# A change to a kernel

A Trainium2 kernel in raw Bass. Each change is traced through the code before it is run; then its result is given, and at the end why.

## The inputs

The reference program's inputs, by name, type and shape:

~~~text
x: int32 [64, 256]
L0_tok_embed_weight: float32 [68, 128]
L0_attn_attention_weights: float32 [128, 128]
L0_ffn_router_w: float32 [128, 8]
L0_ffn_w1: float32 [8, 128, 512]
L0_ffn_b1: float32 [8, 512]
L0_ffn_w2: float32 [8, 512, 128]
L0_ffn_b2: float32 [8, 128]
L0_ffn_gamma: float32 [8, 128]
L0_ffn_beta: float32 [8, 128]
L1_attn_W_in: float32 [644, 128]
L1_attn_conv_w: float32 [384, 1, 4]
L1_attn_conv_b: float32 [384]
L1_attn_A_log: float32 [4]
L1_attn_dt_bias: float32 [4]
L1_attn_D: float32 [4]
L1_attn_norm_w: float32 [256]
L1_attn_W_out: float32 [128, 256]
L1_ffn_W1: float32 [128, 128]
L1_ffn_b1: float32 [128]
L1_ffn_W2: float32 [128, 128]
L1_ffn_b2: float32 [128]
~~~

## The kernel

This version passes the check below. Parts that the changes do not touch are left out, as marked.

~~~python
from contextlib import ExitStack
import concourse.bass as bass
from concourse import mybir
F32 = mybir.dt.float32
F32R = mybir.dt.float32r
U8 = mybir.dt.uint8
I32 = mybir.dt.int32
U32 = mybir.dt.uint32
ALU = mybir.AluOpType
ACT = mybir.ActivationFunctionType
AX = mybir.AxisListType
P = 128
BANK = 512
EPS_LN = 1e-5
EPS_FFN = 1e-6
EPS_RMS = 1e-5
def lm_tower(nc, x, emb, attn_w, router_w, w1, b1, w2, b2, gamma, beta,
             W_in, conv_w, conv_b, A_log, dt_bias, Dskip, norm_w, W_out,
             tri_w1, tri_b1, tri_w2, tri_b2, out):
    B, T = x.shape
    V, D = emb.shape
    E, _, F = w1.shape
    FT = F // P
    CONV, _, TAPS = conv_w.shape
    H = A_log.shape[0]
    DI = norm_w.shape[0]
    HD = DI // H
    NS = (CONV - DI) // 2
    CB = CONV // P
    ND = 4 * H
    RR = B * V
    N2 = 2 * P
    NI = RR // N2
    NTILE = RR // P
    CH = T // P
    NCH = B * CH
    TOPK = 2
    NX = (TOPK * RR + E * (N2 - 1)) // N2
    NSL = 2 * NX
    W12 = 2 * F + FT
    W3 = F + 3 * D
    NK = RR // N2
    assert D == P and CH == 2 and RR % N2 == 0 and V < P and F % P == 0 and RR * TOPK < 1 << 20
    ctx = ExitStack()
    with ctx:
        def sb(name, shape, dt=F32):
            return ctx.enter_context(nc.sbuf_tensor(name, shape, dt))
        def sem(name):
            return ctx.enter_context(nc.semaphore(name))
        bank = [ctx.enter_context(nc.psum_tensor(f"bank{i}", [P, BANK], F32)) for i in range(8)]
        REGION = 16384 + 1920
        early = ExitStack()
        x_hi, x_lo = (early.enter_context(nc.sbuf_tensor(n, [P, 2, N2], F32R, side="right")) for n in ("x_hi", "x_lo"))
        up_w = early.enter_context(nc.sbuf_tensor("up_w", [P, 4, W12], F32R, side="right"))
        down_w = early.enter_context(nc.sbuf_tensor("down_w", [P, 4, W3], F32, side="right"))
        region = [early.enter_context(nc.sbuf_tensor("early", [P, REGION - 4 * N2 - 4 * (W12 + W3)], F32, side="right"))]
        xrow_r = up_w[:, :, 0:2 * D].rearrange("p q (j d) -> p q j d", j=2)
        place = [0]
        def phase():
            place[0] = 0
        def take(shape, dt=F32):
            size = 1
            for s in shape[1:]:
                size *= s
            view = region[0][0:shape[0], place[0]:place[0] + size]
            place[0] += size
            assert place[0] <= region[0].shape[1], place[0]
            if dt != F32:
                view = view.bitcast(dt)
            if len(shape) > 2:
                axes = "abcd"[:len(shape) - 1]
                view = view.rearrange(f"p ({' '.join(axes)}) -> p {' '.join(axes)}",
                                      **dict(zip(axes[1:], shape[2:])))
            return view
        ident = sb("ident", [P, P])
        upper = sb("upper", [P, P])
        later = sb("later", [P, P])
        later_r = ctx.enter_context(nc.sbuf_tensor("later_r", [P, P], F32R))
        mean_w = sb("mean_w", [P, P])
        vocab = sb("vocab", [V, 1])
        experts8 = sb("experts8", [P, E])
        rev8 = sb("rev8", [P, E])
        half_pow = sb("half_pow", [P, 1])
        eps_ln = sb("eps_ln", [P, 1])
        eps_ffn = sb("eps_ffn", [P, 1])
        onehot = sb("onehot", [V, B, T], U8)
        hT = sb("hT", [P, RR])
        xT = sb("xT", [P, RR])
        arena = sb("arena", [P, NCH * P])
        up_t = arena[:, 0:E * W12].rearrange("p (e w) -> p e w", e=E)
        down_t = arena[:, E * W12:E * (W12 + W3)].rearrange("p (e w) -> p e w", e=E)
        RAW = E * W12
        tok_r = x_hi[0:B, 0, :]
        sel_r = x_hi[0:B, 1, 0:B]
        h3 = arena[:, :]
        region_first = region[0]
        region[0] = xT
        phase()
        emb_sb = take([V, D])
        attn_sb = take([D, D])
        router_sb = sb("router_sb", [D, E])
        b1_rows = take([E * FT, P])
        NZX = 2 * DI + 2 * NS
        win_rows = take([P, NZX // P, D])
        windt_rows = take([H, D])
        win_T = sb("win_T", [D, NZX])
        windt_T = sb("windt_T", [D, H])
# ... lines 108 to 113 left out
        upper_r = ctx.enter_context(nc.sbuf_tensor("upper_r", [P, P], F32R))
        dt_all = ctx.enter_context(nc.sbuf_tensor("dt_all", [V, B, ND], F32R))
# ... lines 116 to 124 left out
        trib2_bc = sb("trib2_bc", [P, P])
        counts = sb("counts", [V, B])
        rden = sb("rden", [V, B])
        lne = take([V, D])
        lneT = take([D, V])
        projT = take([D, V])
        tanh_s = take([V, V])
        expT = take([V, V])
        stat = sb("stat", [P, 16])
        GA = 4
        weighted = take([V, 2, GA, D])
        embc = take([V, D])
        ssq = take([V, 4, GA])
        sdv_h = take([V, 4, GA])
        rstd_h = take([V, 4, GA])
        spare = down_w[0:V, :, :].rearrange("v q w -> v (q w)")[:, 0:7 * GA * D].rearrange("v (q j d) -> v q j d", q=7, j=GA)
        h1rows, crows = spare[:, 0:4], spare[:, 4:7]
        tok_i = take([B, T], I32)
        region[0] = region_first
        phase()
        logits = take([P, NK * 2, E])
        top_v = take([P, TOPK, NTILE])
        first = take([P, TOPK, NTILE])
        score = take([P, 2, NTILE, E])
        gdiff = take([P, NTILE])
        gexp = take([P, NTILE])
        pick = take([P, TOPK, NTILE, E])
        pos = take([P, TOPK, 3, NTILE])
        kept = place[0]
        w1_sb = take([P, E, F])
        csq = take([V, 2, GA, D])
        xrows = take([V, 4, GA, D])
        unused = csq.rearrange("v s j d -> v (s j d)").rearrange("v (n t) -> v n t", t=T)
        count_tile = take([P, NX])
        count_lo = take([P, P])
        count_hi = take([P, NSL])
        row_id = take([P, NTILE])
        place[0] = kept
        mask, placed, prod = (take([P, NTILE, E]) for _ in range(3))
        total, cum, carry = (take([P, E, NTILE]) for _ in range(3))
        tiles_more = take([P, E, RR // N2])
        tiles_of = take([P, 4, E])
        tile_past = take([P, NX, E - 1])
        tile_e = take([P, NX])
        HOT = 8
        lo_hot = [x.rearrange("p s n -> p (s n)").rearrange("p (q w) -> p q w", w=P) for x in (x_hi, x_lo)]
        hi_hot = take([P, HOT, NSL])
        hi_row = up_w[:, 0, 0:HOT * NSL].rearrange("p (q w) -> p q w", w=NSL)
        count256 = sb("count256", [P, RR // N2])
        gates = sb("gates", [P, NTILE, TOPK])
        pos_u = sb("pos_u", [P, TOPK, NTILE], U32)
        slot_row = sb("slot_row", [P, NSL], U32)
        tile_ei = sb("tile_ei", [P, NX], I32)
        xd = nc.dram_tensor("xd", [RR, D], F32, kind="Internal").ap()
        hd = nc.dram_tensor("hd", [RR, D], F32, kind="Internal").ap()
        sd = nc.dram_tensor("sd", [RR, 3 * D], F32, kind="Internal").ap()
        yd = nc.dram_tensor("yd", [NX * N2, D], F32, kind="Internal").ap()
# ... lines 182 to 186 left out
        yrow = take([P, 4, 2, D])
        hid = take([P, 2, FT, N2])
        bns = take([P, 2, 2, 6])
        agg = take([P, 2, 2, 2])
        sdv = take([P, 2, 2])
        rsd = take([P, 2, 2])
        place[0] = NTILE * D
        yg = take([P, 4, TOPK, D])
        x2 = take([P, 2, D])
# ... lines 196 to 201 left out
        def rounded(name, shape):
            return ctx.enter_context(nc.sbuf_tensor(name, shape, F32R, side="right"))
# ... lines 204 to 208 left out
        LATE = REGION - 4 * T - 12 * D - 2 * CH * ND - 2 * CH * H * P
        region[0] = ctx.enter_context(nc.sbuf_tensor("late", [P, LATE], F32, side="right"))
# ... lines 211 to 243 left out
        TD = 4
        phase()
        NT = NCH // TD
# ... lines 247 to 259 left out
        S = {n: sem(n) for n in names}
        class Chain:
            def __init__(self, eng, name):
                self.eng, self.sem, self.base, self.n = eng, S[name], 0, 0
            def start(self, base):
                self.base, self.n = base, 0
            def link(self, ins):
                self.n += 1
                ins.then_inc(self.sem, 1)
                self.eng.wait_ge(self.sem, self.base + self.n)
        def bc_rows(ap, n):
            return ap.unsqueeze(0).to_broadcast([n] + list(ap.shape))
        def turn(m, r, lag):
            return m + (r - lag) // 4
        def rolling(eng, step, count, body, depth, first=0):
            first = max(first, -(-depth // body))
            full = count // body
            for k in range(first * body):
                step(k // body, k % body, lambda lag: k >= lag)
            with eng.Fori(first, full) as m:
                for r in range(body):
                    step(m, r, lambda lag: True)
            for k in range(full * body, count + depth):
                step(k // body, k % body, lambda lag: k - lag < count)
        def wait_past(eng, name, value):
            if not (isinstance(value, int) and value <= 0):
                eng.wait_ge(S[name], value)
        def held(eng, value):
            return value if isinstance(value, int) else eng.snap(value)
        TAPS_LEFT = TAPS - 1
        COUNT_DVE = B // 2 - 12
        COUNT_ACT = range(COUNT_DVE)
        N_ATT, N_ROUT, N_FFN = 2, 13 + CH + CB, 3 + E
        ROWS_BEFORE = [32 * (B // GA // 4) for q in range(4)]
        ROWS_STORED = [ROWS_BEFORE[q] + 32 * ((NTILE + 3 - q) // 4) for q in range(4)]
        block = ctx.enter_context(nc.Block())
        @block.sync
        def _(sp):
            sp.dma_start(tok_i, x).then_inc(S["tok_ld"], 16)
            att = [(emb_sb[:, :], emb), (attn_sb[:, :], attn_w)]
            for dst, src in att:
                sp.dma_start(dst, src).then_inc(S["ld_att"], 16)
            sp.dma_start(w1_sb, w1.rearrange("e d f -> d e f")).then_inc(S["ld_w1"], 16)
            rout = [(router_sb[:, :], router_w), (b1_rows[:, :], b1.rearrange("e (c p) -> (e c) p", p=P)),
                    (win_rows[:, :, :], W_in[0:NZX, :].rearrange("(c p) d -> p c d", p=P)),
                    (windt_rows[:, :], W_in[NZX:NZX + H, :]),
                    (wout_rows[:, :], W_out), (tri1_rows[:, :], tri_w1), (tri2_rows[:, :], tri_w2),
                    (normw_rows, norm_w.rearrange("(c p) -> c p", p=P)),
                    (tap_col[:, :, :], conv_w.rearrange("(c p) o k -> p c (o k)", p=P)),
                    (alog_bc[:, :], bc_rows(A_log, P)), (dtb_bc[:, :], bc_rows(dt_bias, V)),
                    (trib1_col[:, :], tri_b1.unsqueeze(1)), (trib2_bc[:, :], bc_rows(tri_b2, P))]
            rout += [(d_bc[:, c, :], bc_rows(Dskip, P)) for c in range(CH)]
            rout += [(bias_col[:, c:c + 1], conv_b[c * P:(c + 1) * P].unsqueeze(1)) for c in range(CB)]
            for dst, src in rout:
                sp.dma_start(dst, src).then_inc(S["ld_rout"], 16)
            for n, src in enumerate((b2, gamma, beta)):
                sp.dma_start(down_t[:, :, F + n * D:F + (n + 1) * D], bc_rows(src, P)).then_inc(S["ld_ffn"], 16)
            for e in range(E):
                sp.dma_start(down_t[:, e, 0:F].rearrange("p (c d) -> p c d", d=D),
                             w2[e].rearrange("(c p) d -> p c d", p=P)).then_inc(S["ld_ffn"], 16)
            for k in range(B // GA + 1):
                q, p = k % 4, (k - 1) % 4
                if k < B // GA:
                    sp.wait_ge(S["at_h"], k + 1)
                    sp.dma_start(hd.rearrange("(b v) d -> v b d", v=V)[:, k * GA:(k + 1) * GA, :], h1rows[:, q]).then_inc(S[f"row_st{q}"], 16)
                if k >= 1:
                    sp.wait_ge(S["at_x"], k)
                    sp.dma_start(xd.rearrange("(b v) d -> v b d", v=V)[:, (k - 1) * GA:k * GA, :], xrows[:, p]).then_inc(S[f"row_st{p}"], 16)
            def expert_weights(m, r, k):
                e = sp.value_load(tile_ei[0:1, bass.ds(k, 1)], min_val=0, max_val=E - 1)
                wait_past(sp, "f_relu", 2 * (k - 3))
                sp.dma_start(up_w[:, r:r + 1, :].bitcast(F32), up_t[:, bass.ds(e, 1), :]).then_inc(S[f"ring{r}"], 16)
                wait_past(sp, "f_y", k - 3)
                sp.dma_start(down_w[:, r:r + 1, :], down_t[:, bass.ds(e, 1), :]).then_inc(S[f"ld_d{r}"], 16)
            def expert_sp(m, r, valid):
                k = 4 * m + r
                if valid(0):
                    expert_weights(m, r, k)
                if isinstance(m, int) and k == 3:
                    for q in range(4):
                        sp.wait_ge(S[f"row_st{q}"], ROWS_BEFORE[q])
                    sp.dma_start(hrows, hd.rearrange("(n p) d -> p n d", p=P)).then_inc(S["ld_h"], 16)
                if valid(4):
                    sp.wait_ge(S["f_y"], k - 3)
                    sp.dma_start(yd.rearrange("(n p) d -> p n d", p=P)[:, bass.ds(2 * (k - 4), 2), :], yrow[:, r]).then_inc(
                        S[f"st{r}"], 16)
            sp.wait_ge(S["ld_ffn"], 16 * N_FFN)
            sp.wait_ge(S["w1_cut"], 2)
            sp.wait_ge(S["x_slot"], 1)
# ... lines 349 to 351 left out
            def combine_sp(m, r, valid):
                k = 4 * m + r
                if valid(3):
                    q = (r - 3) % 4
                    rows = sd.rearrange("(n p) d -> p n d", p=P)[:, bass.ds(k - 3, 1), :]
                    sp.wait_ge(S["x_slot"], 1)
                    sp.wait_ge(S["n_lo"], NX + k - 2)
                    sp.dma_start(rows[:, :, 0:2 * D], xrow_r[:, q:q + 1].rearrange("p a j d -> p a (j d)").bitcast(F32)).then_inc(
                        S[f"row_st{q}"], 16)
                    sp.dma_start(rows[:, :, 2 * D:3 * D], h2[:, q:q + 1, :]).then_inc(S[f"row_st{q}"], 16)
            rolling(sp, combine_sp, NTILE, 4, 3)
            def sequence_sp(m, r, valid):
                k = 4 * m + r
                if valid(2):
                    s = (r - 2) % 2
                    sp.wait_ge(S["k_s"], k - 1)
                    sp.dma_start(cz[0:NS, s, :], sbc[NS:2 * NS, s, :]).then_inc(S[f"cz{s}"], 16)
                if valid(0):
                    sp.wait_ge(S["s_dt"], 1)
                    wait_past(sp, "k_hg", k - 3)
                    sp.dma_start(rows_r[:, r:r + 1, :].bitcast(F32), sd.rearrange("(b v) d -> v b d", v=V)[:, bass.ds(k, 1), :]).then_inc(
                        S[f"ring{r}"], 16)
            for q in range(4):
                sp.wait_ge(S[f"row_st{q}"], ROWS_STORED[q])
            sp.wait_ge(S["s_dt"], 1)
            rolling(sp, sequence_sp, B, 4, 2)
            rows = out.rearrange("b (c p) d -> p (b c) d", p=P)
            with sp.Fori(1, NT // 4 + 1) as m:
                for q in range(4):
                    sp.wait_ge(S["m_fin"], 4 * m - 3 + q)
                    sp.dma_start(rows[:, bass.ds(4 * TD * m - (4 - q) * TD, TD), :], fin[:, q]).then_inc(S[f"st{q}"], 16)
            for q in range(4):
                sp.wait_ge(S[f"st{q}"], 16 * (NT // 4 + (NX + 3 - q) // 4))
        @block.gpsimd
        def _(pool):
# ... lines 387 to 409 left out
            for t, n, scale, per in ((count256, RR // N2, N2, 0), (count_tile, NX, 1, 0), (count_lo, P, 1, 0),
                                     (count_hi, NSL, 1, 0), (row_id, NTILE, P, 1)):
                g.iota(t[:, :], pattern=[[scale, n]], base=-RR // 2 if t is row_id else 0, channel_multiplier=per,
                       allow_small_or_imprecise_dtypes=True).then_inc(S["const_ok"], 1)
            pool.wait_ge(S["ld_w1"], 16)
            g.tensor_copy(up_t[:, :, 0:F].bitcast(F32R), w1_sb).then_inc(S["w1_cut"], 1)
            pool.wait_ge(S["w1_cut"], 1)
            g.tensor_tensor(up_t[:, :, F:2 * F].bitcast(F32R), w1_sb, up_t[:, :, 0:F], ALU.subtract).then_inc(S["w1_cut"], 1)
            pool.wait_ge(S["e_ln"], 1)
            for k in range(B // GA):
                q, s, c = k % 4, k % 2, k % 3
                pool.wait_ge(S["at_c"], k + 1)
                wait_past(pool, "at_ss", k - 1)
                g.tensor_tensor(csq[:, s], crows[:, c], crows[:, c], ALU.mult).then_inc(S["at_sq"], 1)
                wait_past(pool, f"row_st{q}", 32 * (k // 4))
                g.tensor_tensor(h1rows[:, q].rearrange("v j d -> v (j d)"), crows[:, c].rearrange("v j d -> v (j d)"),
                                stat[0:V, 6:7].to_broadcast([V, GA * D]), ALU.add).then_inc(S["at_h"], 1)
            def gather(dst, src, rows, sem):
                g.indirect_dma_start(out=dst, out_offset=None, in_=src,
                                     in_offset=bass.IndirectOffsetOnAxis(ap=rows, axis=0)).then_inc(S[sem], 16)
            for q in range(4):
                pool.wait_ge(S[f"row_st{q}"], ROWS_BEFORE[q])
            pool.wait_ge(S["x_slot"], 1)
            for i in range(NX + 2):
                if i < NX:
                    wait_past(pool, "f_tr", i - 3)
                    wait_past(pool, "f_xb", i - 3)
                    for j in range(2):
                        gather(xg[:, i % 4, j, :], xd, slot_row[:, 2 * i + j:2 * i + j + 1], f"ga{i % 4}")
                k = i - 2
                if k >= 0:
                    pool.wait_ge(S[f"ga{k % 4}"], 32 * (k // 4 + 1))
                    pool.wait_ge(S[f"ld_d{k % 4}"], 16 * (k // 4 + 1))
                    wait_past(pool, "n_sum", k - 1)
                    g.tensor_tensor(xb[:, k % 2].rearrange("p (j d) -> p j d", d=D), xg[:, k % 4],
                                    down_w[:, k % 4, F:F + D].unsqueeze(1).to_broadcast([P, 2, D]), ALU.add).then_inc(S["f_xb"], 1)
            for q in range(4):
                pool.wait_ge(S[f"st{q}"], 16 * ((NX + 3 - q) // 4))
            for n in range(NTILE):
                pool.wait_ge(S["n_sum"], NX + max(n - 3, 0))
                for j in range(TOPK):
                    gather(yg[:, n % 4, j, :], yd, pos_u[:, j, n:n + 1], f"ga{n % 4}")
            pool.wait_ge(S["s_dt"], 1)
            for q in range(4):
                pool.wait_ge(S[f"row_st{q}"], ROWS_STORED[q])
            pool.wait_ge(S["ld_rout"], 16 * N_ROUT)
            g.memset(cz, 0.0).then_inc(S["zero_ok"], 1)
            g.tensor_copy(later_r[:, :], later[:, :])
            g.tensor_copy(upper_r[:, :], upper[:, :]).then_inc(S["zero_ok"], 1)
            def heads(ap):
                return ap.rearrange("p c (h d) -> p (c h) d", h=H)
            def over_heads(ap):
                return ap.rearrange("p c h -> p (c h)").unsqueeze(2).to_broadcast([P, CH * H, HD])
            def step(m, r, valid):
                k = 4 * m + r
# ... lines 465 to 469 left out
                if valid(0):
# ... lines 471 to 476 left out
                    for part, masks in enumerate((amask_hi, amask_lo)):
                        g.affine_select(out=masks[:, 0], in_=steps[:, 0, part * H:(part + 1) * H].unsqueeze(2).to_broadcast([P, H, P]),
                                        compare_op=ALU.is_ge, fill=0.0, base=0, pattern=[[0, H], [1, P]],
                                        channel_multiplier=-1).then_inc(S["k_mask"], 1)
                if valid(3):
                    i, s, q = k - 3, (r - 3) % 2, (r - 3) % 4
                    pool.wait_ge(S["k_sq"], i + 1)
                    wait_past(pool, "k_rs", i - 1)
                    g.tensor_tensor(rms[:, s, :], ssum[:, s, :], half_pow[:, :].to_broadcast([P, CH]), ALU.pow).then_inc(S["k_pw"], 1)
                if valid(3):
                    i, s, q = k - 3, (r - 3) % 2, (r - 3) % 4
                    pool.wait_ge(S["k_pw"], 2 * i + 1)
                    if valid(1):
                        pool.wait_ge(S["k_dec"], 2 * i + 6)
                    g.tensor_tensor(rinv[:, s, 0, :], rms[:, s, :], eps_ln[:, :].to_broadcast([P, CH]), ALU.add).then_inc(S["k_pw"], 1)
                if valid(1):
                    i, s, q = k - 1, (r - 1) % 2, (r - 1) % 4
# ... lines 494 to 503 left out
                if valid(1):
                    i, s, q = k - 1, (r - 1) % 2, (r - 1) % 4
                    pool.wait_ge(S["k_ms"], i + 1)
                    wait_past(pool, "k_xtl", i - 1)
                    g.tensor_tensor(edge0[:, s, :], decay[:, s, 0, :, P - 1], upper[:, P - 1:P].to_broadcast([P, H]), ALU.mult).then_inc(S["k_e0"], 1)
                if valid(1):
                    i, s, q = k - 1, (r - 1) % 2, (r - 1) % 4
# ... lines 511 to 515 left out
                if valid(1):
# ... lines 517 to 520 left out
                    g.tensor_tensor(xtail[:, :].rearrange("p (h d) -> p h d", h=H), xdt[:, 0, :].rearrange("p (h d) -> p h d", h=H),
                                    edge0[:, s, :].unsqueeze(2).to_broadcast([P, H, HD]), ALU.mult).then_inc(S["k_xtl"], 1)
                if valid(0):
                    i, s, q = k - 0, r % 2, r % 4
# ... lines 525 to 535 left out
            def mlp_pool(m, r, valid):
                k = 4 * m + r
                if valid(0):
                    now = k - 3 if isinstance(k, int) else pool.snap(k - 3)
                    pool.wait_ge(S["k_fin"], B)
                    wait_past(pool, "m_fin", now)
                    g.tensor_tensor(res[:, r], h3[:, bass.ds(k * TD * P, TD * P)].rearrange("p (c d) -> p c d", d=D),
                                    trib2_bc[:, :].unsqueeze(1).to_broadcast([P, TD, D]), ALU.add).then_inc(S["m_res"], 1)
            rolling(pool, mlp_pool, NT, 4, 3)
        @block.tensor
        def _(pe):
# ... lines 547 to 557 left out
            for n in range(B // 2):
# ... lines 559 to 562 left out
                if n == 23:
# ... lines 564 to 574 left out
                    t.transpose(bank[2][:, P:2 * P], tri2_rows[:, :], ident[:, :])
                    t.transpose(bank[2][:, 2 * P:2 * P + E * FT], b1_rows[:, :], ident[0:E * FT, 0:E * FT]).then_inc(S["w_tr"], 1)
            pe.wait_ge(S["e_exp"], 1)
            pe.wait_ge(S["e_cnt"], 1)
# ... lines 579 to 581 left out
            def logits_of(k):
                pe.wait_ge(S["at_s"], k + 1)
                for n in range(k * GA * V // P, (k + 1) * GA * V // P):
                    last = mm(bank[0][:, n * E:(n + 1) * E], hT[:, n * P:(n + 1) * P], router_sb[:, :], start=True, stop=True)
                last.then_inc(S["r_lg"], 1)
# ... lines 587 to 605 left out
            for c in range(NTILE * TOPK // 4):
# ... lines 607 to 609 left out
                    last = mm(bank[4][:, 0:NSL], lo_hot[c % 2][:, j, :], hi_row[:, q % HOT, :],
                              start=(q == 0), stop=(q == NTILE * TOPK - 1))
                last.then_inc(S["x_hotu"], 1)
            def up(t, s, count):
                pe.wait_ge(S["n_lo"], t + 1)
                pe.wait_ge(S[f"ring{s}"], 16 * (count + 1))
                for hb in range(FT // 2):
                    wait_past(pe, "f_relu", 2 * (t - 2) + hb + 1)
                    u = bank[2 * (s % 2) + hb]
                    for f in range(2):
                        ft = 2 * hb + f
                        for n, (w, rows) in enumerate(((0, x_hi), (0, x_lo), (F, x_hi))):
                            last = mm(u[:, f * N2:(f + 1) * N2], up_w[:, s, w + ft * P:w + (ft + 1) * P], rows[:, s % 2, :],
                                      start=(n == 0), stop=(n == 2))
                    last.then_inc(S["f_up"], 1)
            def down(t, s, count):
                pe.wait_ge(S["f_relu"], 2 * t + 2)
                pe.wait_ge(S[f"ld_d{s}"], 16 * (count + 1))
                wait_past(pe, "n_sum", t - 1)
                for j in range(2):
                    for ft in range(FT):
                        last = mm(bank[4 + s % 2][:, j * D:(j + 1) * D], hid[:, s % 2, ft, j * P:(j + 1) * P],
                                  down_w[:, s, ft * D:(ft + 1) * D], start=(ft == 0), stop=(ft == FT - 1))
                last.then_inc(S["f_dn"], 1)
            def expert_pe(m, r, valid):
                k = 4 * m + r
                if valid(0):
                    pe.wait_ge(S[f"ga{r}"], 32 * (m + 1))
                    wait_past(pe, "n_lo", k - 1)
                    for j in range(2):
                        last = t.transpose(bank[6 + r % 2][:, j * P:(j + 1) * P], xg[:, r, j, :], ident[:, :])
                    last.then_inc(S["f_tr"], 1)
                if valid(1):
                    up(k - 1, (r - 1) % 4, turn(m, r, 1))
                if valid(2):
                    down(k - 2, (r - 2) % 4, turn(m, r, 2))
            pe.wait_ge(S["x_slot"], 1)
            rolling(pe, expert_pe, NX, 4, 2)
            def combine_pe(m, r, valid):
                k = 4 * m + r
                if valid(2):
                    pe.wait_ge(S["g_x"], k - 1)
                    wait_past(pe, "g_cx", k - 3)
                    t.transpose(bank[r % 2][:, 0:P], x2[:, r % 2, :], ident[:, :]).then_inc(S["g_tx"], 1)
            rolling(pe, combine_pe, NTILE, 4, 2)
            pe.wait_ge(S["g_cx"], NTILE)
            for b in range(B):
                last = mm(bank[4][0:V, b * H:(b + 1) * H], xT[:, b * V:(b + 1) * V], windt_T[:, :], start=True, stop=True)
            last.then_inc(S["s_raw"], 1)
            P_X, P_BC, Z, SEG, Y, TURN, SC, OUT = bank
            def step(m, r, valid):
                k = 4 * m + r
                if valid(4):
# ... lines 663 to 691 left out
                if valid(1):
# ... lines 693 to 702 left out
                    for c in range(CH):
                        last = mm(P_BC[:, T + P + c * ND:T + P + (c + 1) * ND], hot_r[:, q, c * P:(c + 1) * P],
                                  dt_all[:, bass.ds(i, 1), :].rearrange("v a n -> v (a n)"), start=True, stop=True)
                    last.then_inc(S["k_dtp"], 1)
                if valid(2):
# ... lines 708 to 844 left out
        def _(act):
# ... lines 846 to 873 left out
            def expert_act(m, r, valid):
# ... lines 875 to 879 left out
                for hb in range(FT // 2):
# ... lines 881 to 890 left out
                    if valid(3) and hb == 0:
                        s = (r - 3) % 2
                        act.wait_ge(S["n_var"], k - 2)
                        a.activation(sdv[:, s, :], agg[:, s, :, 1], ACT.Sqrt, bias=eps_ffn[:, :]).then_inc(S["n_sd"], 1)
            act.wait_ge(S["w_trc"], 3)
            rolling(act, expert_act, NX, 4, 3)
            def combine_act(m, r, valid):
# ... lines 898 to 901 left out
                if valid(1):
                    q = (r - 1) % 4
                    act.wait_ge(S["g_x"], k)
                    wait_past(act, f"row_st{q}", ROWS_BEFORE[q] + 32 * turn(m, r, 1))
                    a.copy(xrow_r[:, q, 0, :], x2[:, (r - 1) % 2, :]).then_inc(S["n_hi"], 1)
                if valid(3):
                    act.wait_ge(S["g_tx"], k - 2)
                    a.copy(xT[:, bass.ds((k - 3) * P, P)], bank[(r - 3) % 2][:, 0:P]).then_inc(S["g_cx"], 1)
            rolling(act, combine_act, NTILE, 4, 3)
            act.wait_ge(S["ld_rout"], 16 * N_ROUT)
# ... lines 912 to 916 left out
            P_X, P_BC, Z, SEG, Y, TURN, SC, OUT = bank
            def step(m, r, valid):
# ... lines 919 to 973 left out
                if valid(0):
                    i, s, q = k - 0, r % 2, r % 4
                    wait_past(act, "k_hg", i - 3)
                    a.copy(hot_r[:, q, :], onehot[:, bass.ds(i, 1), :].rearrange("v a t -> v (a t)")).then_inc(S["k_hot"], 1)
                if valid(3):
                    i, s, q = k - 3, (r - 3) % 2, (r - 3) % 4
# ... lines 980 to 1012 left out
            def mlp_act(m, r, valid):
                k = 4 * m + r
                if valid(1):
                    q = (r - 1) % 2
                    act.wait_ge(S["m_xt"], k)
                    wait_past(act, "m_1", k - 2)
                    a.copy(xnT[:, q, :], bank[q][:, :]).then_inc(S["m_xtc"], 1)
                if valid(2):
                    act.wait_ge(S["m_1"], k - 1)
                    wait_past(act, "m_2", k - 3)
                    a.activation(gel[:, r % 2, :], bank[2 + r % 2][:, :], ACT.Gelu, bias=trib1_col[:, :]).then_inc(S["m_gel"], 1)
            rolling(act, mlp_act, NT, 4, 3)
        @block.vector
        def _(dve):
# ... lines 1027 to 1031 left out
            link(v.bn_aggr(stat[0:V, 6:8], stat[0:V, 0:6]))
            v.tensor_scalar(stat[0:V, 8:9], stat[0:V, 7:8], EPS_LN, None, ALU.add).then_inc(S["e_var"], 1)
            v.tensor_scalar(embc[:, :], emb_sb[:, :], stat[0:V, 6:7], None, ALU.subtract)
            dve.wait_ge(S["e_sd"], 1)
# ... lines 1036 to 1066 left out
            v.tensor_tensor(tri2_T[:, :], bank[2][:, P:2 * P], upper[:, :], ALU.mult)
            v.tensor_copy(up_t[:, :, 2 * F:W12], bank[2][:, 2 * P:2 * P + E * FT].rearrange("p (e c) -> p e c", e=E)).then_inc(S["w_trc"], 1)
            dve.wait_ge(S["e_rden"], 1)
            for k in range(B // GA + 2):
# ... lines 1071 to 1085 left out
                if k >= 2:
                    dve.wait_ge(S["at_rs"], k - 1)
                    wait_past(dve, f"row_st{q}", 32 * ((k - 2) // 4))
                    wait_past(dve, "at_t", k - 5)
                    v.tensor_tensor(xrows[:, q], crows[:, (k - 2) % 3], rstd_h[:, q, :].unsqueeze(2).to_broadcast([V, GA, D]), ALU.mult).then_inc(S["at_x"], 1)
            def each(ap):
                return ap.unsqueeze(2).to_broadcast([P, NTILE, E])
# ... lines 1093 to 1108 left out
            dve.wait_ge(S["r_ge"], 1)
            link(v.tensor_scalar(gates[:, :, 1], gexp[:, :], 1.0, None, ALU.add))
            v.memset(carry[:, :, 0:1], 0.0)
            link(v.reciprocal(gates[:, :, 0], gates[:, :, 1]))
            link(v.tensor_tensor(gates[:, :, 1], gexp[:, :], gates[:, :, 0], ALU.mult))
            def flat(ap):
                return ap.rearrange("p e n -> p (e n)")
            dve.wait_ge(S["x_cnt"], 1)
            link(v.tensor_scalar(total, bank[1][:, 0:NTILE * E].rearrange("p (n e) -> p e n", e=E), float(P), None, ALU.mult))
            link(v.tensor_tensor_scan(flat(cum), flat(carry), flat(total), 0.0, ALU.mult, ALU.add))
            link(v.tensor_tensor(tiles_more, cum[:, :, NTILE - 1:NTILE].to_broadcast([P, E, RR // N2]),
                                 count256[:, :].unsqueeze(1).to_broadcast([P, E, RR // N2]), ALU.is_gt))
            link(v.tensor_reduce(tiles_of[:, 0], tiles_more, AX.X, ALU.add))
            link(v.tensor_tensor_scan(tiles_of[:, 1], tiles_of[:, 3], tiles_of[:, 0], 0.0, ALU.mult, ALU.add))
            v.tensor_tensor(tile_past, count_tile.unsqueeze(2).to_broadcast([P, NX, E - 1]),
                            tiles_of[:, 1, 0:E - 1].unsqueeze(1).to_broadcast([P, NX, E - 1]), ALU.is_ge)
            link(v.tensor_tensor(tiles_of[:, 2], tiles_of[:, 1], tiles_of[:, 0], ALU.subtract))
            link(v.tensor_scalar(tiles_of[:, 2], tiles_of[:, 2], float(N2), -1.0, ALU.mult, ALU.add))
            link(v.tensor_reduce(tile_e, tile_past, AX.X, ALU.add))
            v.tensor_copy(tile_ei[:, :], tile_e)
            link(v.tensor_tensor(cum, cum, total, ALU.subtract))
            link(v.tensor_tensor(cum, cum, tiles_of[:, 2].unsqueeze(2).to_broadcast([P, E, NTILE]), ALU.add))
            link(v.tensor_tensor(placed, bank[0][:, 0:NTILE * E].rearrange("p (n e) -> p n e", e=E), cum.rearrange("p e n -> p n e"), ALU.add))
            for s in range(TOPK):
# ... lines 1133 to 1138 left out
            for c in range(NTILE // 2):
                o, n = 4 * (c % 2), 2 * c
                def four(ap, width):
                    return ap.rearrange("p (s n) w -> p s n w", s=TOPK) if width is None else ap.unsqueeze(3).to_broadcast([P, TOPK, 2, width])
                wait_past(dve, "x_hotu", c - 1)
                v.tensor_tensor(four(lo_hot[c % 2], None), count_lo.unsqueeze(1).unsqueeze(1).to_broadcast([P, TOPK, 2, P]),
                                four(pos[:, :, 2, n:n + 2], P), ALU.is_equal)
                v.tensor_tensor(four(hi_hot[:, o:o + 4, :], None), count_hi.unsqueeze(1).unsqueeze(1).to_broadcast([P, TOPK, 2, NSL]),
                                four(pos[:, :, 1, n:n + 2], NSL), ALU.is_equal).then_inc(S["x_hit"], 1)
                dve.wait_ge(S["x_hit"], c + 1)
                v.tensor_tensor(four(hi_row[:, o:o + 4, :], None), four(hi_hot[:, o:o + 4, :], None),
                                row_id[:, n:n + 2].unsqueeze(1).unsqueeze(3).to_broadcast([P, TOPK, 2, NSL]), ALU.mult).then_inc(S["x_hot"], 1)
            dve.wait_ge(S["x_hotu"], NTILE * TOPK // 4)
            v.tensor_scalar(slot_row[:, :], bank[4][:, 0:NSL], float(RR // 2), None, ALU.add).then_inc(S["x_slot"], 1)
            def expert_dve(m, r, valid):
                k = 4 * m + r
                if valid(0):
                    dve.wait_ge(S["n_hi"], k + 1)
                    v.tensor_tensor(x_lo[:, r % 2, :], bank[6 + r % 2][:, 0:N2], x_hi[:, r % 2, :].bitcast(F32), ALU.subtract).then_inc(S["n_lo"], 1)
                if valid(3):
                    q, s = (r - 3) % 4, (r - 3) % 2
                    dve.wait_ge(S["n_sd"], k - 2)
                    v.reciprocal(rsd[:, s, :], sdv[:, s, :])
                    for j in range(2):
                        rows = pre[:, s, j * D:(j + 1) * D]
                        last = v.scalar_tensor_tensor(out=rows, in0=rows, scalar=agg[:, s, j, 0:1], in1=down_w[:, q, F + D:F + 2 * D],
                                                      op0=ALU.subtract, op1=ALU.mult)
                    last.then_inc(S["f_ug"], 1)
                    wait_past(dve, f"st{q}", 16 * turn(m, r, 3))
                    dve.wait_ge(S["f_ug"], k - 2)
                    for j in range(2):
                        last = v.scalar_tensor_tensor(out=yrow[:, q, j, :], in0=pre[:, s, j * D:(j + 1) * D], scalar=rsd[:, s, j:j + 1],
                                                      in1=down_w[:, q, F + 2 * D:F + 3 * D], op0=ALU.mult, op1=ALU.add)
                    last.then_inc(S["f_y"], 1)
                if valid(2):
                    s = r % 2
                    dve.wait_ge(S["f_dn"], k - 1)
                    dve.wait_ge(S["f_xb"], k - 1)
                    v.tensor_tensor(pre[:, s], bank[4 + s][:, 0:N2], xb[:, s], ALU.add).then_inc(S["n_sum"], 1)
                    dve.wait_ge(S["n_sum"], k - 1)
                    for j in range(2):
                        last = v.bn_stats(bns[:, s, j, :], pre[:, s, j * D:(j + 1) * D])
                    last.then_inc(S["n_bn"], 1)
                    dve.wait_ge(S["x_slot"], 1)
                    dve.wait_ge(S["n_bn"], k - 1)
                    for j in range(2):
                        last = v.bn_aggr(agg[:, s, j, :], bns[:, s, j, :])
                    last.then_inc(S["n_var"], 1)
            rolling(dve, expert_dve, NX, 4, 3)
            def combine_dve(m, r, valid):
                k = 4 * m + r
                if valid(1):
# ... lines 1191 to 1193 left out
                    wait_past(dve, "g_tx", k - 2)
                    dve.wait_ge(S["n_hi"], NX + k - 2 if not isinstance(k, int) else NX + max(k - 2, 0))
                    dve.wait_ge(S["n_rs"], k)
                    v.tensor_scalar(x2[:, s, :], h2[:, (r - 1) % 4, :], g_agg[:, s, 0:1], g_rs[:, s:s + 1], ALU.subtract, ALU.mult).then_inc(S["g_x"], 1)
                if valid(0):
                    s = r % 2
                    dve.wait_ge(S[f"ga{r}"], 32 * (m + 1 + (NX + 3 - r) // 4))
                    wait_past(dve, f"row_st{r}", ROWS_BEFORE[r] + 32 * m)
                    v.scalar_tensor_tensor(out=h2[:, r, :], in0=yg[:, r, 0, :], scalar=gates[:, bass.ds(k, 1), 0], in1=hrows[:, bass.ds(k, 1), :].rearrange("p a d -> p (a d)"),
                                           op0=ALU.mult, op1=ALU.add).then_inc(S["g_ha"], 1)
                    dve.wait_ge(S["g_ha"], k + 1)
                    v.scalar_tensor_tensor(out=h2[:, r, :], in0=yg[:, r, 1, :], scalar=gates[:, bass.ds(k, 1), 1], in1=h2[:, r, :],
                                           op0=ALU.mult, op1=ALU.add).then_inc(S["n_sum"], 1)
                    dve.wait_ge(S["n_sum"], NX + k + 1)
# ... lines 1208 to 1217 left out
            dve.wait_ge(S["s_l"], 1)
            link(v.tensor_scalar(a_neg[:, :], a_neg[:, :], -1.0, None, ALU.mult))
            dve.wait_ge(S["s_raw"], 1)
            link(v.tensor_tensor(dt_t[:, 0, :].rearrange("p (b h) -> p b h", h=H), bank[4][0:V, 0:B * H].rearrange("p (b h) -> p b h", h=H),
                                 dtb_bc[:, :].unsqueeze(1).to_broadcast([V, B, H]), ALU.add))
            link(v.tensor_scalar(dt_t[:, 2, :], dt_t[:, 0, :], -1.0, None, ALU.mult))
            v.tensor_tensor(dt_t[:, 1, :], dt_t[:, 0, :], dt_t[:, 2, :], ALU.max).then_inc(S["s_v"], 1)
            dve.wait_ge(S["s_e"], 1)
            v.tensor_scalar(dt_t[:, 2, :], dt_t[:, 1, :], 1.0, None, ALU.add).then_inc(S["s_v"], 1)
            dve.wait_ge(S["s_v"], 2)
            link(v.tensor_scalar(dt_t[:, 3, :], dt_t[:, 2, :], 1.0, None, ALU.subtract))
            dve.wait_ge(S["s_l"], 2)
            link(v.tensor_scalar(dt_t[:, 2, :], dt_t[:, 3, :], 0.0, None, ALU.is_equal))
# ... lines 1231 to 1242 left out
            P_X, P_BC, Z, SEG, Y, TURN, SC, OUT = bank
# ... lines 1244 to 1368 left out
_INS = ['x', 'L0_tok_embed_weight', 'L0_attn_attention_weights', 'L0_ffn_router_w', 'L0_ffn_w1', 'L0_ffn_b1',
# ... lines 1370 to 1372 left out
def kernel(**inputs):
# ... lines 1374 to 1379 left out
    for name in _INS:
        a = _np.ascontiguousarray(inputs[name])
        arrays[f"in_{name}"] = a
        args.append(nc.dram_tensor(f"in_{name}", a.shape, _mybir.dt.from_np(a.dtype), kind="ExternalInput").ap())
    b, t = inputs['x'].shape
    d = inputs['L0_tok_embed_weight'].shape[1]
    out = nc.dram_tensor("out", (b, t, d), _mybir.dt.float32, kind="ExternalOutput").ap()
# ... lines 1387 to 1390 left out
~~~

## The check

Each version is built for the chip and then run in the instruction-level simulator with its race detector on. The run must end, and the outputs must be finite and agree with the reference within bounds. A version can fail by a data race, a semaphore race, a deadlock, NaN or inf, wrong values, a read of memory that it has not written, or a refusal by the build. The simulator fills memory that was never written with NaN and refuses most reads of bytes that still belong to an earlier tile.

## Change 1, to the kernel above

~~~diff
--- before.py
+++ after.py
@@ -38,7 +38,7 @@
     NX = (TOPK * RR + E * (N2 - 1)) // N2
     NSL = 2 * NX
     W12 = 2 * F + FT
-    W3 = F + 3 * D
+    W3 = 3 * D
     NK = RR // N2
     assert D == P and CH == 2 and RR % N2 == 0 and V < P and F % P == 0 and RR * TOPK < 1 << 20
     ctx = ExitStack()
@@ -88,8 +88,8 @@
         xT = sb("xT", [P, RR])
         arena = sb("arena", [P, NCH * P])
         up_t = arena[:, 0:E * W12].rearrange("p (e w) -> p e w", e=E)
-        down_t = arena[:, E * W12:E * (W12 + W3)].rearrange("p (e w) -> p e w", e=E)
-        RAW = E * W12
+        norm_t = arena[:, E * W12:E * (W12 + W3)].rearrange("p (e w) -> p e w", e=E)
+        down_t = arena[:, E * (W12 + W3):E * (W12 + W3 + F)].rearrange("p (e w) -> p e w", e=E)
         tok_r = x_hi[0:B, 0, :]
         sel_r = x_hi[0:B, 1, 0:B]
         h3 = arena[:, :]
@@ -137,8 +137,6 @@
         ssq = take([V, 4, GA])
         sdv_h = take([V, 4, GA])
         rstd_h = take([V, 4, GA])
-        spare = down_w[0:V, :, :].rearrange("v q w -> v (q w)")[:, 0:7 * GA * D].rearrange("v (q j d) -> v q j d", q=7, j=GA)
-        h1rows, crows = spare[:, 0:4], spare[:, 4:7]
         tok_i = take([B, T], I32)
         region[0] = region_first
         phase()
@@ -150,8 +148,9 @@
         gexp = take([P, NTILE])
         pick = take([P, TOPK, NTILE, E])
         pos = take([P, TOPK, 3, NTILE])
-        kept = place[0]
-        w1_sb = take([P, E, F])
+        w1_sb = up_t[:, :, F:2 * F]
+        h1rows = take([V, 4, GA, D])
+        crows = take([V, 3, GA, D])
         csq = take([V, 2, GA, D])
         xrows = take([V, 4, GA, D])
         unused = csq.rearrange("v s j d -> v (s j d)").rearrange("v (n t) -> v n t", t=T)
@@ -159,7 +158,6 @@
         count_lo = take([P, P])
         count_hi = take([P, NSL])
         row_id = take([P, NTILE])
-        place[0] = kept
         mask, placed, prod = (take([P, NTILE, E]) for _ in range(3))
         total, cum, carry = (take([P, E, NTILE]) for _ in range(3))
         tiles_more = take([P, E, RR // N2])
@@ -313,7 +311,7 @@
             for dst, src in rout:
                 sp.dma_start(dst, src).then_inc(S["ld_rout"], 16)
             for n, src in enumerate((b2, gamma, beta)):
-                sp.dma_start(down_t[:, :, F + n * D:F + (n + 1) * D], bc_rows(src, P)).then_inc(S["ld_ffn"], 16)
+                sp.dma_start(norm_t[:, :, n * D:(n + 1) * D], bc_rows(src, P)).then_inc(S["ld_ffn"], 16)
             for e in range(E):
                 sp.dma_start(down_t[:, e, 0:F].rearrange("p (c d) -> p c d", d=D),
                              w2[e].rearrange("(c p) d -> p c d", p=P)).then_inc(S["ld_ffn"], 16)
@@ -330,7 +328,7 @@
                 wait_past(sp, "f_relu", 2 * (k - 3))
                 sp.dma_start(up_w[:, r:r + 1, :].bitcast(F32), up_t[:, bass.ds(e, 1), :]).then_inc(S[f"ring{r}"], 16)
                 wait_past(sp, "f_y", k - 3)
-                sp.dma_start(down_w[:, r:r + 1, :], down_t[:, bass.ds(e, 1), :]).then_inc(S[f"ld_d{r}"], 16)
+                sp.dma_start(down_w[:, r:r + 1, :], norm_t[:, bass.ds(e, 1), :]).then_inc(S[f"ld_d{r}"], 16)
             def expert_sp(m, r, valid):
                 k = 4 * m + r
                 if valid(0):
@@ -442,7 +440,7 @@
                     pool.wait_ge(S[f"ld_d{k % 4}"], 16 * (k // 4 + 1))
                     wait_past(pool, "n_sum", k - 1)
                     g.tensor_tensor(xb[:, k % 2].rearrange("p (j d) -> p j d", d=D), xg[:, k % 4],
-                                    down_w[:, k % 4, F:F + D].unsqueeze(1).to_broadcast([P, 2, D]), ALU.add).then_inc(S["f_xb"], 1)
+                                    down_w[:, k % 4, 0:D].unsqueeze(1).to_broadcast([P, 2, D]), ALU.add).then_inc(S["f_xb"], 1)
             for q in range(4):
                 pool.wait_ge(S[f"st{q}"], 16 * ((NX + 3 - q) // 4))
             for n in range(NTILE):
@@ -622,17 +620,17 @@
                             last = mm(u[:, f * N2:(f + 1) * N2], up_w[:, s, w + ft * P:w + (ft + 1) * P], rows[:, s % 2, :],
                                       start=(n == 0), stop=(n == 2))
                     last.then_inc(S["f_up"], 1)
-            def down(t, s, count):
+            def down(t, s, e):
                 pe.wait_ge(S["f_relu"], 2 * t + 2)
-                pe.wait_ge(S[f"ld_d{s}"], 16 * (count + 1))
                 wait_past(pe, "n_sum", t - 1)
                 for j in range(2):
                     for ft in range(FT):
                         last = mm(bank[4 + s % 2][:, j * D:(j + 1) * D], hid[:, s % 2, ft, j * P:(j + 1) * P],
-                                  down_w[:, s, ft * D:(ft + 1) * D], start=(ft == 0), stop=(ft == FT - 1))
+                                  down_t[:, bass.ds(e, 1), ft * D:(ft + 1) * D].rearrange("p a c -> p (a c)"), start=(ft == 0), stop=(ft == FT - 1))
                 last.then_inc(S["f_dn"], 1)
             def expert_pe(m, r, valid):
                 k = 4 * m + r
+                down_e = pe.value_load(tile_ei[0:1, bass.ds(k - 2, 1)], min_val=0, max_val=E - 1) if valid(2) else None
                 if valid(0):
                     pe.wait_ge(S[f"ga{r}"], 32 * (m + 1))
                     wait_past(pe, "n_lo", k - 1)
@@ -642,8 +640,9 @@
                 if valid(1):
                     up(k - 1, (r - 1) % 4, turn(m, r, 1))
                 if valid(2):
-                    down(k - 2, (r - 2) % 4, turn(m, r, 2))
+                    down(k - 2, (r - 2) % 4, down_e)
             pe.wait_ge(S["x_slot"], 1)
+            pe.wait_ge(S["ld_ffn"], 16 * N_FFN)
             rolling(pe, expert_pe, NX, 4, 2)
             def combine_pe(m, r, valid):
                 k = 4 * m + r
@@ -1158,17 +1157,18 @@
                 if valid(3):
                     q, s = (r - 3) % 4, (r - 3) % 2
                     dve.wait_ge(S["n_sd"], k - 2)
+                    dve.wait_ge(S[f"ld_d{q}"], 16 * (turn(m, r, 3) + 1))
                     v.reciprocal(rsd[:, s, :], sdv[:, s, :])
                     for j in range(2):
                         rows = pre[:, s, j * D:(j + 1) * D]
-                        last = v.scalar_tensor_tensor(out=rows, in0=rows, scalar=agg[:, s, j, 0:1], in1=down_w[:, q, F + D:F + 2 * D],
+                        last = v.scalar_tensor_tensor(out=rows, in0=rows, scalar=agg[:, s, j, 0:1], in1=down_w[:, q, D:2 * D],
                                                       op0=ALU.subtract, op1=ALU.mult)
                     last.then_inc(S["f_ug"], 1)
                     wait_past(dve, f"st{q}", 16 * turn(m, r, 3))
                     dve.wait_ge(S["f_ug"], k - 2)
                     for j in range(2):
                         last = v.scalar_tensor_tensor(out=yrow[:, q, j, :], in0=pre[:, s, j * D:(j + 1) * D], scalar=rsd[:, s, j:j + 1],
-                                                      in1=down_w[:, q, F + 2 * D:F + 3 * D], op0=ALU.mult, op1=ALU.add)
+                                                      in1=down_w[:, q, 2 * D:3 * D], op0=ALU.mult, op1=ALU.add)
                     last.then_inc(S["f_y"], 1)
                 if valid(2):
                     s = r % 2
~~~

### Trace

1. The hunks in order.
 - `W3` drops from F + 3D to 3D. It sizes `down_w` and the `early` region.
 - `down_t` is split into `norm_t` and a new `down_t` in `arena`. `RAW` goes.
 - `spare` in `down_w` goes.
 - `w1_sb` becomes `up_t[:, :, F:2 * F]`. `h1rows` and `crows` are taken from the region, and the `kept` rewind goes.
 - b2, gamma and beta load into `norm_t`. The ring DMA copies `norm_t` to `down_w`.
 - Pool's `down_w` slice moves to 0:D.
 - PE `down` reads `down_t` by a loaded expert number. Its `ld_d` wait goes and a `ld_ffn` wait comes.
 - DVE gains a `ld_d{q}` wait, and its slices move to D:2D and 2D:3D.

2. Sizes. `FT // 2` with `2 * (s % 2) + hb` filling banks 0 to 3 gives FT = 4, F = 512, and `n == 23` suits B = 64. With V = 64 and E = 8, RR = 4096, NTILE = 32, NK = 16, NX = 10232 // 256 = 39 and NSL = 78. W12 = 1028. The old `down_w` was 4 × 896 = 3584 floats, exactly 7·GA·D.

3. Does the arena still hold all? `up_t` takes 8224, `norm_t` 8 × 384 = 3072 up to 11296, and `down_t` 8 × 512 = 4096 up to 15392. The arena has 16384. The three ranges are disjoint and cover the same span as before.

4. Does the early region hold without the rewind? New size: 18304 − 1024 − 4 × 1412 = 11632 floats.
 - logits 256, top_v 64, first 64, score 512, gdiff 32, gexp 32, pick 512, pos 192: 1664.
 - h1rows 2048: 3712. crows 1536: 5248. csq 1024: 6272. xrows 2048: 8320.
 - count_tile 39, count_lo 128, count_hi 78, row_id 32: 8597.
 - Six tiles of 256: 10133. tiles_more 128, tiles_of 32, tile_past 273, tile_e 39: 10605. hi_hot 624: 11229.
 This is below 11632 by 403 floats. The early total stays at REGION, so SBUF does not grow.

5. w1. The DMA writes `up_t[:, :, F:2F]` and increments `ld_w1`; Pool waits for 16. The copy writes 0:F and raises `w1_cut` to 1. Pool waits for that, then subtracts with the output on the same addresses as `w1_sb`. Does the in-place form lose data? Input and output elements coincide with equal size and order, so each is read before its own write. SP waits for `w1_cut` 2 before copying `up_t`. DVE's bias copy writes 2F:W12, which is disjoint. GpSimd operands are all in SBUF. This closes.

6. h1rows and crows now lie at 1664 to 5248, where expert-phase tiles come later. `place[0] = NTILE * D` places `hrows` most likely at 0 to 4096. Can its DMA overwrite a live h1rows? At k = 3 SP waits for every `row_st{q}` at ROWS_BEFORE = 32 × 4 = 128. Each quarter gets four h1rows stores and four xrows stores of 16, total 128, so the stores are complete. xrows stores follow `at_x`, by which DVE has read crows; h1rows stores follow `at_h`, by which Pool has read them. SP also waited for `x_slot`, after DVE's routing reads.
 `xg` and the rest (exact places left out) are first written by gathers behind the same four waits and `x_slot`. hid, pre and xb follow from `ga`, `f_up` and `f_xb`. csq's reader is ahead of `at_ss`, and crows → xrows on DVE is ahead of `at_x`. The maker of crows is left out; only its address moved.

7. Early loads of `down_w`: before, its bytes also held crows and h1rows. Now nothing in phase one touches them, so the first ring DMA conflicts with less than before. `hi_row` is in `up_w`, is read by PE, and is closed by `x_slot`.

8. Ring of `down_w`. SP at tile k waits for `f_y` ≥ k − 3, that is tiles 0 to k − 4 done. Pool's read of tile k − 4 raised `f_xb`, which DVE awaited before `n_sum`, and so before `f_y`. DVE's read of tile k − 3 at trip k waits for 16·(turn + 1). At k = 3, q = 0: 16. At k = 7: r = 3, m = 1, turn = 1: 32. At k = 41, tile 38: q = 2, turn = 10 + (1 − 3) // 4 = 9: 160, and slot 2 holds tiles 2, 6, …, 38, ten loads. This matches. Can a later load meet the wait early? The next load of the slot needs this tile's `f_y`, so no. The Trainium skill's DMA page warns of two DMAs in flight sharing a semaphore; here there is one per slot.

9. Slices: b2 is n = 0, 0:D, added by Pool; gamma D:2D and beta 2D:3D are used by DVE. They match the loads `norm_t[:, :, n * D:(n + 1) * D]`.

10. PE `down`. Which expert? Tile k − 2 reads `tile_ei[k − 2]`, and SP loads up weights for tile k by `tile_ei[k]`, so they pair. Trips: k = 2 reads 0; m = 5, r = 1 reads 19; last k = 40 reads 38 of 39. `rolling` starts the Fori at 1 with full = 9, so the tail is k = 36 to 40. `tile_e` counts E − 1 comparisons, so it lies in 0 to 7. DVE's write to `tile_ei` precedes `x_slot`, which PE awaits; DVE is a strict FIFO, and further linked DVE ops stand between.

11. `down_t` readiness: PE waits for 16 × 11 = 176 on `ld_ffn`: three norm loads plus eight w2 loads, the full total, so a partial count cannot meet it. The SP loads have no dependency on PE, so no cycle.

12. Legality: the moving operand is [P, 128] fp32 in SBUF, starting at a 4-byte multiple; dim 0 is still the partition. `rearrange("p a c -> p (a c)")` merges a size-1 axis whose step is F with a run of 128. Is that mergeable? A single-count axis adds no address step, so the pattern is a plain run; how the builder judges it is unshown. `dt_all[:, bass.ds(i, 1), :]` shows register-based moving operands on PE, though with a full row. PE registers per body: four loads, small.

13. Removed PE wait: PE no longer reads `down_w`. `hid` is behind `f_relu` 2t + 2, and bank 4 + s%2 behind `n_sum` t − 1, both kept.

14. Later reuse: `h3` overwrites `down_t` in the state phase. PE's down matmuls raise `f_dn`, awaited by DVE before `n_sum`, before the combine and everything after it. By the skill's PSUM page, matmuls complete in program order, so later PE signals also cover them. The rounded and late buffers begin after the same chain; late takes keep their offsets. The h3 writer in `step` is left out.

15. Names: no printed line still uses `RAW`, `kept` or `spare`; the left-out ones cannot be judged.

16. Weighing: no fault was found. The riskiest new access is PE's indexed read of `down_t`, closed by `pe.wait_ge(S["ld_ffn"], 16 * N_FFN)` and the `x_slot` wait before `value_load`. Residual risk is a build refusal at the merged view or a name in unseen lines. The forecast is a pass.

Verdict before the run: it passes the check (chance of passing: 82 in 100).

### Result

The version passed the check.

## Why change 1 passed

A near version failed with a data race:

~~~text
RaceCondition: Single-core race (core 0)
WRITE(early) without proper synchronization with prior op READ(early) that updates row_st2 to 112, but this WRITE only waited on row_st2 >= 96. The prior op is SDMA packets on HWDGE queue of SP (qSPDynamicHW) engines 0,1,2,3 (#60 on engine 0).
Prior Instruction I-140 :  SP DMACopy wait:S[at_h]>=15 out=[dt.float32@hd_set+487424:[[128, 68], [8704, 4], [1, 128]]] in=[dt.float32@early_set+2792:[[11632, 68], [128, 4], [1, 128]]] queue=qSPDynamicHW mode=Copy oob_is_err=True cce_op=AluOpType.bypass single_packet=False ant_dge_precooked=True  update:S[row_st2]+=16
[cut]
~~~

From that version to this one:

~~~diff
--- before.py
+++ after.py
@@ -149,5 +149,4 @@
         pick = take([P, TOPK, NTILE, E])
         pos = take([P, TOPK, 3, NTILE])
-        kept = place[0]
         w1_sb = up_t[:, :, F:2 * F]
         h1rows = take([V, 4, GA, D])
@@ -160,5 +159,4 @@
         count_hi = take([P, NSL])
         row_id = take([P, NTILE])
-        place[0] = kept
         mask, placed, prod = (take([P, NTILE, E]) for _ in range(3))
         total, cum, carry = (take([P, E, NTILE]) for _ in range(3))
~~~

The easiest place to break was the store of `h1rows`, now in `early`. SP reads each slot by DMA after `at_h`. The DVE loop's last wait for slot 2 is `wait_past(dve, f"row_st{q}", 32 * ((k - 2) // 4))` at k - 2 = 14, that is 96. The last `hd` store from slot 2, k = 14, raises `row_st2` to 112. DVE's routing writes come later without a wait for it.

The near version had `kept = place[0]` after `pos` and `place[0] = kept` after `row_id`. Its message gives `early` width 11632, 68 partitions and offset 2792. With NTILE = 34, `kept` is 1768, and slot 2 of `h1rows` spans 2792 to 3304. The rewound `total`, `cum` and `carry` span 2584 to 3400, on top of it. The racing write is likely one of these; the printed part does not name it.

Without the rewind the routing tiles start at 8709, behind all row buffers, and `hi_hot` ends at 11493, 139 floats short of 11632. In the passing kernel the rewound tiles (1768 to 4552) lay only on `w1_sb` (1768 to 5864), read early by Pool, while `h1rows` sat in `down_w`. The deciding rule, from the message, is that an engine's write must be ordered after the completion of the earlier DMA read; here the wait stopped short of that read's full count. A chip run: not run.

The trace in hindsight. The forecast was right. Step 4 decided the space, but no step tested DVE's routing writes against the last `h1rows` stores, which is what the missing rewind protects; step 6 tested only the later tiles.

False: step 2, "V = 64", "RR = 4096, NTILE = 32, NK = 16, NX = 10232 // 256 = 39 and NSL = 78": 68, 4352, 34, 17, 10744 // 256 = 41, 82. Step 4, "11229" and "by 403 floats": 11493 and 139. Step 6, "1664 to 5248" and "0 to 4096": 1768 to 5352 and 0 to 4352. Step 10, "full = 9", "k = 36 to 40", "38 of 39": 10, 40 to 42, 40 of 41.

Steps 6, 14 and 15 rested partly on left-out lines. The pass settles the build doubt over the merged view and the unseen names.

To carry over. When a buffer read by DMA moves into a region whose allocation pointer is rewound, list what is laid over it and check that each overlaying write waits for the last DMA's full count, not the previous trip's. Take the shapes from printed facts before trusting a margin.
